# A change to a kernel

A Trainium2 kernel in raw Bass. Each change is traced through the code before it is run; then its result is given, and at the end why.

## The inputs

From the reference program:

~~~python
kernel_name = 'mk_gnn_resnorm_d2_gnn_r64_40e1db'
~~~

The reference program's inputs, by name, type and shape:

~~~text
x: float32 [100000, 32]
src: int32 [25000]
dst: int32 [25000]
edge_attr_3: float32 [25000, 3]
edge_weight: float32 [25000]
edge_weight1: float32 [25000, 1]
L0_gnn_W1: float32 [96, 32]
L0_gnn_b1: float32 [32]
L0_gnn_W2: float32 [32, 32]
L0_gnn_b2: float32 [32]
L0_gnn_W3: float32 [32, 32]
L0_gnn_b3: float32 [32]
L0_gnn_W4: float32 [32, 32]
L0_gnn_b4: float32 [32]
L1_gnn_w1: float32 [1, 64]
L1_gnn_b1: float32 [64]
L1_gnn_w2: float32 [64, 384]
L1_gnn_b2: float32 [384]
~~~

## The kernel

This version passes the check below. Parts that the changes do not touch are left out, as marked.

~~~python
from contextlib import ExitStack
from math import sqrt
import concourse.bass as bass
from concourse import mybir
F32 = mybir.dt.float32
BF16 = mybir.dt.bfloat16
I32 = mybir.dt.int32
ALU = mybir.AluOpType
ACT = mybir.ActivationFunctionType
AX_X = mybir.AxisListType.X
P = 128
N, E, D = 100000, 25000, 32
J = 4
WIN = P * J
NW = -(-N // WIN)
NPAD = NW * WIN
NT = -(-E // P)
HT = NT // 2
QT = NT // 4
LO = 64
G = 4
NG = NT // G
NB = NW // G
BC = G * P
BURST, LINED = 8, 7
U = 7
NU = NT // U
UP = (U + 1) // 2
ROW = P + 8
PAD_NODE = N + P
OTHER = 1 << 17
FAR = float(1 << 40)
EPS = 1e-5
HID, RC = 64, 384
IN_RANGE = "a prefix sum of counts that add up to the number of rows"
assert NT == NW and NG * G == NT and NB == NG and 2 * HT == NT and NG % 7 == 0
assert PAD_NODE + NT * P - E <= NPAD <= OTHER and NPAD * P < 1 << 24
C_00 = 0.25
C_10 = sqrt(3.0 / 32.0)
C_11_0 = sqrt(1.0 / 32.0)
C_11_1 = sqrt(3.0 / 64.0)
C_11_2 = 0.375
def wait(eng, sem, value):
    if value > 0:
        eng.wait_ge(sem, value)
def act_copy(act, out, in_):
    return act.activation(out, in_, ACT.Copy)
class Count:
    def __init__(self, sem):
        self.sem, self.n = sem, 0
    def up(self, instruction):
        instruction.then_inc(self.sem, 1)
        self.n += 1
def staged(stages, n):
    for s in range(n + len(stages) - 1):
        for k in reversed(range(len(stages))):
            if stages[k] and 0 <= s - k < n:
                stages[k](s - k)
def gnn_kernel(nc, x, x_t, dst, src, ea, ew, ew1, w0, b0, rwc, rwb, out):
    def dram(name, shape):
        return nc.dram_tensor(name, shape, F32, kind="Internal").ap()
    def windows(a):
        return a.rearrange("(w p j) f -> p w (j f)", p=P, j=J)
    out_w = windows(out)
    x1_d = dram("x1_d", (NPAD, D))
    x1_w = windows(x1_d)
    ew_d = dram("ew_d", (NT, P))
    placed = [dram(f"placed{c}", (NT + 1, P, ROW)) for c in range(2)]
    with ExitStack() as ctx:
        def sb(name, shape, dt=F32):
            return ctx.enter_context(nc.sbuf_tensor(name, shape, dt))
        def scope():
            stack = ExitStack()
            return stack, lambda name, shape, dt=F32: stack.enter_context(nc.sbuf_tensor(name, shape, dt))
        def sem(name):
            return ctx.enter_context(nc.semaphore(name))
        def ring(make, name, n, *a):
            return [make(f"{name}{h}", *a) for h in range(n)]
        early, sb_e = scope()
        oh = sb_e("oh", [P, NT, NW], BF16)
        cnt_sb = sb_e("cnt_sb", [QT, 4, NW], BF16)
        cum = sb_e("cum", [LO + QT, 2, 2 * NW], BF16)
        pick = sb_e("pick", [LO + QT, QT], BF16)
        under = sb_e("under", [QT, LO + QT], BF16)
        upto = sb_e("upto", [QT, LO + QT], BF16)
        esel = sb_e("esel", [P, 2 * QT - 1], BF16)
        tot_sb = sb_e("tot_sb", [HT, 2, P])
        ubig = sb_e("ubig", [HT, 2, NW])
        lower = sb_e("lower", [P, P], BF16)
        every = sb_e("every", [P, P], BF16)
        ones = sb_e("ones", [HT, P])
        cmp_sb = sb_e("cmp_sb", [HT, 2, NT])
        startc = sb_e("startc", [HT, 2])
        start_ci = sb_e("start_ci", [HT, 2], I32)
        junk = ring(sb_e, "junk", 4, [P, NW])
        start_f = sb_e("start_f", [1, NW])
        start_i = sb_e("start_i", [1, NW], I32)
        vectors, sb_v = scope()
        relsq = sb_v("relsq", [P, NT, 3])
        rsum = sb_v("rsum", [P, NT])
        rnorm = sb_v("rnorm", [P, NT])
        rinv = sb_v("rinv", [P, NT])
        iota_i = sb_v("iota_i", [P, NW], I32)
        vectors.close()
        rw_raw = sb_e("rw_raw", [P, RC])
        rw_t = sb_e("rw_t", [P, 8, 8])
        rb_raw = sb_e("rb_raw", [P, RC])
        rb = sb_e("rb", [P, 16, 24])
        rb_h = sb_e("rb_h", [P, 16, 24], BF16)
        half = sb_e("half", [P, 1])
        piece = sb_e("piece", [P, 3])
        early.close()
        res = sb("res", [P, NW, P])
        rec = sb("rec", [P, NT, 8])
        src_i = sb("src_i", [P, NT], I32)
        jm = sb("jm", [P, NT, J])
        iota = sb("iota", [P, NW])
        w128 = sb("w128", [P, NW])
        wxb = sb("wxb", [P, 2, NT])
        wx_i = sb("wx_i", [1, 2, NT], I32)
        t0_i = sb("t0_i", [1, 2, NW], I32)
# ... lines 122 to 143 left out
        ordered, sb_o = scope()
        lined = ring(sb_o, "lined", LINED, [P, G, D])
        other_i = sb_o("other_i", [P, NT], I32)
        size = sb_o("size", [P, NT])
        near = sb_o("near", [P, NT])
        whole_i = sb_o("whole_i", [P, NT], I32)
        row_i = sb_o("row_i", [P, NT], I32)
        part_f = sb_o("part_f", [P, 2, NT])
        bit = sb_o("bit", [P, 2, NT])
        kqs = sb_o("kqs", [P, NT])
        wjs = sb_o("wjs", [P, NT, J])
        ordered.close()
        walks, sb_w = scope()
        pw = ring(sb_w, "pw", 6, [P, G, ROW])
        woh = ring(sb_w, "woh", 4, [P, G, P])
        xin = ring(sb_w, "xin", 4, [P, BC])
        scatters, sb1 = scope()
        key_i = sb1("key_i", [P, 2, NT], I32)
        pos_i = sb1("pos_i", [P, 2, NT], I32)
        wj = sb1("wj", [P, NT, J])
        p_i = sb1("p_i", [P, NT], I32)
        bit_i = sb1("bit_i", [P, 2, NT], I32)
        bit_f = sb1("bit_f", [P, 2, NT])
        other_f = sb1("other_f", [P, NT])
        pcol_i = sb1("pcol_i", [P, 1], I32)
        pcol = sb1("pcol", [P, 1])
        gat = sb1("gat", [P, NT, D])
        pay = ring(sb1, "pay", 4, [P, G, ROW])
        xt = ring(sb1, "xt", 2, [P, P])
        w_f = sb1("w_f", [P, 2, NT])
        kq_f = sb1("kq_f", [P, NT])
        j_f = sb1("j_f", [P, 2, NT])
        key_t = sb1("key_t", [P, 2, NT], I32)
        ew_c = sb1("ew_c", [P, NT])
        ew1_c = sb1("ew1_c", [P, NT])
        rel = sb1("rel", [P, NT, 3])
        pos_f = sb1("pos_f", [P, 2, NT])
        src_j = sb1("src_j", [P, NT], I32)
        zrow = sb1("zrow", [P, ROW])
        scatters.close()
        mlp, sb2 = scope()
        ewt = sb2("ewt", [HT, 2, P])
        src_n = sb2("src_n", [P, NT], I32)
        j_i = sb2("j_i", [P, NT], I32)
        j_n = sb2("j_n", [P, NT])
        hid = [ring(sb2, f"hid{n}_", 2, [P, BC]) for n in range(4)]
        hx = ring(sb2, "hx", 2, [P, BC])
        both = ring(sb2, "both", 2, [P, BC])
        ysq = ring(sb2, "ysq", 2, [P, BC])
        ssq = ring(sb2, "ssq", 2, [P, 2 * G * J])
        vps = sb2("vps", [P, 2 * G * J])
        newt = sb2("newt", [P, 2 * G * J])
        root = ring(sb2, "root", 2, [P, 2 * G * J])
        mlp.close()
        walks.close()
        layer_1, sb3 = scope()
        gat1 = ring(sb3, "gat1", 3, [P, U, D])
        arow = ring(sb3, "arow", 2, [P, UP * P])
        ht = ring(sb3, "ht", 2, [P, UP * P])
        rsb = sb3("rsb", [P, U, 16, 24])
        feat5 = ring(sb3, "feat5", 2, [P, U, 8, 5])
        fd = ring(sb3, "fd", 2, [P, U, 2, 8])
        fk = ring(sb3, "fk", 2, [P, U, 3, 2, 8])
        dprod = sb3("dprod", [P, U, 8, 3])
        kp = sb3("kp", [P, 2, U, 8, 3])
        prod = ring(sb3, "prod", 2, [P, U, 16, 40])
        rq = sb3("rq", [P, U, 8, 3])
        msg = sb3("msg", [P, U, D])
        rest = sb3("rest", [P, U, D])
        mean = sb3("mean", [P, U])
        msgc = sb3("msgc", [P, U, D])
        pay1 = ring(sb3, "pay1", 2, [P, U, P])
        oh1 = ring(sb3, "oh1", 2, [P, U, P])
        layer_1.close()
        pw4 = ring(sb, "pw4", 6, [P, G, ROW])
        kr4 = ring(sb, "kr4", 3, [P, G])
        away4 = ring(sb, "away4", 2, [P, G, P])
        oh4 = ring(sb, "oh4", 3, [P, G, P])
        sq4 = ring(sb, "sq4", 3, [P, BC])
        out4 = ring(sb, "out4", 3, [P, BC])
        ssq4 = ring(sb, "ssq4", 2, [P, 4 * G * J])
        root4 = ring(sb, "root4", 2, [P, 4 * G * J])
        vps4 = sb("vps4", [P, 4 * G * J])
        newt4 = sb("newt4", [P, 4 * G * J])
        psum = [ctx.enter_context(nc.psum_tensor(f"bank{n}", [P, 512], F32)) for n in range(8)]
        s_key, s_eld, s_wld, s_dummy = sem("s_key"), sem("s_eld"), sem("s_wld"), sem("s_dummy")
        s_iota, s_zero, s_fill, s_const = sem("s_iota"), sem("s_zero"), sem("s_fill"), sem("s_const")
        s_rsum, s_norm, s_rec, s_wj = sem("s_rsum"), sem("s_norm"), sem("s_rec"), sem("s_wj")
        s_dve = sem("s_dve")
        s_oh, s_cnt, s_cnt_sb, s_tot, s_tot_sb = sem("s_oh"), sem("s_cnt"), sem("s_cnt_sb"), sem("s_tot"), sem("s_tot_sb")
        s_start, s_low, s_base, s_base_sb, s_cmp, s_wx, s_step = sem("s_start"), sem("s_low"), sem("s_base"), sem("s_base_sb"), sem("s_cmp"), sem("s_wx"), sem("s_step")
        s_rank, s_pos, s_pos_i = sem("s_rank"), sem("s_pos"), sem("s_pos_i")
        s_split, s_rt, s_sel, s_dist, s_tile, s_perm = sem("s_split"), sem("s_rt"), sem("s_sel"), sem("s_dist"), sem("s_tile"), sem("s_perm")
        s_begin, s_past, s_size = sem("s_begin"), sem("s_past"), sem("s_size")
        s_other, s_order = sem("s_other"), sem("s_order")
        s_lined, s_gat = ring(sem, "s_lined", LINED + 1), sem("s_gat")
        s_turned, s_xt, s_proj, s_pay, s_meta = sem("s_turned"), sem("s_xt"), sem("s_proj"), sem("s_pay"), sem("s_meta")
        s_store, s_place = ring(sem, "s_store", 4), ring(sem, "s_place", 4)
        s_pw, s_xin, s_woh, s_wmm, s_add = ring(sem, "s_pw", 6), ring(sem, "s_xin", 4), sem("s_woh"), sem("s_wmm"), sem("s_add")
        s_res, s_back, s_kr = sem("s_res"), sem("s_back"), sem("s_kr")
        s_apart, s_away, s_hot = sem("s_apart"), sem("s_away"), sem("s_hot")
        s_ewt, s_ewt_sb, s_ewd = sem("s_ewt"), sem("s_ewt_sb"), sem("s_ewd")
        m_mm = ring(sem, "m_mm", 5)
        m_act = ring(sem, "m_act", 4)
        m_sum, m_hx, m_sq, m_ssq, m_root, m_x1 = sem("m_sum"), sem("m_hx"), sem("m_sq"), sem("m_ssq"), sem("m_root"), sem("m_x1")
        m_st, s_rw, s_rwld, s_spare = sem("m_st"), sem("s_rw"), sem("s_rwld"), sem("s_spare")
        c_gat, c_arow, c_pst, c_away, c_oh = ring(sem, "c_gat", 3), ring(sem, "c_arow", 2), ring(sem, "c_pst", 2), sem("c_away"), sem("c_oh")
        c_feat, c_kp, c_fk, c_ht, c_r, c_rsb = sem("c_feat"), sem("c_kp"), sem("c_fk"), sem("c_ht"), sem("c_r"), sem("c_rsb")
        c_prod, c_sum, c_scal, c_pay, c_mm, c_msg = sem("c_prod"), sem("c_sum"), sem("c_scal"), sem("c_pay"), sem("c_mm"), sem("c_msg")
        z_pw, z_kr, z_away, z_oh, z_mm = ring(sem, "z_pw", 6), sem("z_kr"), sem("z_away"), sem("z_oh"), sem("z_mm")
        z_y, z_sq, z_ssq, z_root, z_out = sem("z_y"), sem("z_sq"), sem("z_ssq"), sem("z_root"), sem("z_out")
        z_st = ring(sem, "z_st", 3)
        S_FIRST, S_EXTRA, D_EXTRA, D_FIRST = (NG * n for n in range(4))
        def pw_landed(i):
            return sum(16 * G if m // NG in (0, 3) else 16 for m in range(i % 6, i + 1, 6))
        def freed(eng, n):
            if n <= D_FIRST:
                wait(eng, s_wmm, n)
            else:
                wait(eng, m_mm[0], n - D_FIRST)
        LATE = 2
        ORDER = [(0, q) for q in range(NG - LATE)] + [(1, q) for q in range(LATE)]
        ORDER += [(0, q) for q in range(NG - LATE, NG)] + [(1, q) for q in range(LATE, NG)]
        BOTH = NG + LATE
        def at(c, q):
            return ORDER.index((c, q))
        def groups_of(c, h, i=2 * NG):
            return len([m for m in range(h, i, 4) if ORDER[m][0] == c])
        def slot_free(eng, i):
            if i >= 4:
                c = ORDER[i - 4][0]
                eng.wait_ge((s_store, s_place)[c][i % 4], (16, 16 * G)[c] * groups_of(c, i % 4, i))
        def all_stored(eng):
            for h in range(4):
                eng.wait_ge(s_store[h], 16 * groups_of(0, h))
        def all_placed(eng):
            for h in range(4):
                eng.wait_ge(s_place[h], 16 * G * groups_of(1, h))
        def added(i):
            return G * min(max(i - S_EXTRA, 0), 2 * NG)
        ADDED = added(D_FIRST)
        def batch(b):
            return res[:, G * b:G * b + G, :]
        def flat(b):
            return batch(b).rearrange("p w c -> p (w c)")
        def nodes(a):
            return a.rearrange("p (n f) -> p n f", f=D)
        def rows(b):
            return batch(b).rearrange("p w (j f) -> p (w j) f", f=D)
        def wins(a):
            return a.rearrange("p (w c) -> p w c", w=G)
        def quarter(bank, k):
            return psum[bank][:, P * k:P * k + P]
        def pair_of(n):
            return psum[n // 2 % 4][:, 0:2 * NW]
        def column(n):
            return pair_of(n)[:, NW * (n % 2):NW * (n % 2) + NW]
        def start_of(m):
            return psum[m // 2][0:LO + QT, NW * (m % 2):NW * (m % 2) + NW]
        def first_rows(sp, to, c, b, landed):
            _, tiles = nc.values_load_multi_w_load_instructions(
                t0_i[0:1, c, G * b:G * b + G], engines=[mybir.EngineType.SP], min_val=0, max_val=NT,
                skip_runtime_bounds_check_because=IN_RANGE)
            for k in range(G):
                sp.dma_start(to[:, k, :], placed[c][bass.ds(tiles[k], 1)].rearrange("t p r -> p (t r)")).then_inc(landed, 16)
        AHEAD, COUNTS, RANKS = 5, 3, 2
        HEAD = -(-(NU - AHEAD) // COUNTS)
        RANKED = HEAD + 1 + -(-NG // RANKS)
        FIRSTS, FIRST_FROM, EXTRAS = 2, 2, 2
        EXTRA_FROM = FIRST_FROM + -(-NG // FIRSTS)
        WALKED = EXTRA_FROM + -(-NG // EXTRAS) + 2
        def count_steps(q):
            return range(min(AHEAD + COUNTS * q, NU), min(AHEAD + COUNTS * (q + 1), NU))
        def rank_groups(q):
            return [NG + g for g in range(max(RANKS * (q - HEAD - 1), 0), min(max(RANKS * (q - HEAD), 0), NG))]
        def first_steps(q):
            return range(min(FIRSTS * max(q - FIRST_FROM, 0), NG), min(FIRSTS * max(q + 1 - FIRST_FROM, 0), NG))
        def extra_steps(q):
            return range(min(EXTRAS * max(q - EXTRA_FROM, 0), NG), min(EXTRAS * max(q + 1 - EXTRA_FROM, 0), NG))
        assert RANKED < NG and first_steps(EXTRA_FROM - 1).stop == NG and extra_steps(WALKED - 1).stop == NG
        WALK = (4, 5, 0, 1, 2, 3)
        BANK = [(0, 1), (2, 2), (3, 3), (4, 4)]
        HELD = [-1, 0, 0, 0]
        BACK = (5, 6, 7)
        RADIAL = (0, 1, 2, 7)
        block = ctx.enter_context(nc.Block())
        @block.sync
        def _(sp):
            sp.dma_start(key_i[:, 0, :], src).then_inc(s_key, 16)
            sp.dma_start(key_i[:, 1, :], dst).then_inc(s_key, 16)
            sp.dma_start(ew1_c[:, :], ew1).then_inc(s_eld, 16)
            sp.dma_start(ew_c[:, :], ew).then_inc(s_eld, 16)
            sp.dma_start(rel[:, :, :], ea).then_inc(s_eld, 16)
            sp.dma_start(wsl[:, :, :], w0).then_inc(s_wld, 16)
            sp.dma_start(bias[:, :], b0).then_inc(s_wld, 16)
            for h in range(2):
                sp.dma_start(rwc_sb[HID * h:HID * h + HID, :], rwc).then_inc(s_wld, 16)
            sp.wait_ge(s_zero, 1)
            for c in range(2):
                sp.dma_start(placed[c][NT], zrow[:, :]).then_inc(s_dummy, 16)
            def load_x(n):
                b = n % NB
                sp.dma_start(wins(xin[n % 4][:, :]), x_t[G * b:G * b + G].rearrange("w p q -> p w q")).then_inc(s_xin[n % 4], 16)
            sp.wait_ge(s_rec, 1)
            for h in range(2):
                sp.dma_start(rw_raw[HID * h:HID * h + HID, :], rwb[0:HID, :]).then_inc(s_rwld, 16)
                sp.dma_start(rb_raw[HID * h:HID * h + HID, :], rwb[HID:HID + 1, :].partition_broadcast(HID)).then_inc(s_rwld, 16)
            for q in range(NG):
                i = at(0, q)
                sp.wait_ge(s_pay, i + 1)
                sp.wait_ge(s_meta, i + 1)
                sp.dma_start(placed[0][G * q:G * q + G].rearrange("t p r -> p t r"), pay[i % 4][:, :, :]).then_inc(s_store[i % 4], 16)
            all_stored(sp)
            sp.wait_ge(s_step, 1)
            sp.wait_ge(s_dummy, 32)
            for b in range(NB):
                if b < 4:
                    load_x(b)
                freed(sp, b - 5)
                first_rows(sp, pw[b % 6], 0, b, s_pw[b % 6])
            def load_extra(i, c):
                g = i % NG
                freed(sp, i - 5)
                wait(sp, s_back, i - 5 - D_EXTRA)
                sp.dma_start(pw[i % 6][:, :, :], placed[c][G * g:G * g + G].rearrange("t p r -> p t r")).then_inc(s_pw[i % 6], 16)
            for i in range(S_EXTRA, S_EXTRA + NG):
                load_extra(i, 0)
            all_placed(sp)
            for i in range(D_EXTRA, D_EXTRA + NG):
                load_extra(i, 1)
            for b in range(NB):
                i = D_FIRST + b
                freed(sp, i - 5)
                wait(sp, s_back, min(i - 5 - D_EXTRA, NG))
                first_rows(sp, pw[i % 6], 1, b, s_pw[i % 6])
                if b >= 5:
                    wait(sp, m_hx, b - 8)
                    load_x(NB + b - 5)
            for b in range(NB - 5, NB):
                wait(sp, m_hx, b - 3)
                load_x(NB + b)
            sp.wait_ge(s_ewt_sb, 1)
            sp.dma_start(ew_d.rearrange("(h r) q -> r h q", h=2), ewt[:, :, :]).then_inc(s_ewd, 16)
            sp.wait_ge(m_x1, NB)
            sp.wait_ge(s_ewd, 16)
            def load_weights(g):
                h = g % 2
                wait(sp, c_ht, g - 1)
                for o in range(2):
                    n = (U + 1 - o) // 2
                    sp.dma_start(arow[h][HID * o:HID * o + HID, 0:P * n].rearrange("p (t q) -> p t q", t=n),
                                 ew_d[U * g + o:U * g + U:2, :].partition_broadcast(HID)).then_inc(c_arow[h], 16)
            def store_3(g):
                h = g % 2
                sp.wait_ge(c_pay, g + 1)
                sp.dma_start(placed[1][U * g:U * g + U, :, 0:P].rearrange("t p r -> p t r"), pay1[h][:, :, :]).then_inc(c_pst[h], 16)
            load_weights(0)
            for g in range(NU + 2):
                if g + 1 < NU:
                    load_weights(g + 1)
                if g >= 2:
                    store_3(g - 2)
            for h in range(2):
                sp.wait_ge(c_pst[h], 16 * len(range(h, NU, 2)))
            sp.wait_ge(c_mm, NU)
            for b in range(NB):
                wait(sp, z_mm, b - 5)
                first_rows(sp, pw4[b % 6], 1, b, z_pw[b % 6])
            for h in range(3):
                sp.wait_ge(z_st[h], 16 * len(range(h, NB, 3)))
        @block.gpsimd
        def _(pool):
            pool.iota(iota_i[:, :], [[1, NW]], base=0, channel_multiplier=0).then_inc(s_iota, 1)
            pool.iota(pcol_i[:, :], [[0, 1]], base=0, channel_multiplier=1).then_inc(s_iota, 1)
            pool.wait_ge(s_key, 32)
            def gather(t):
                pool.indirect_dma_start(gat[:, t, :], None, x,
                                        bass.IndirectOffsetOnAxis(ap=key_i[:, 0, t:t + 1], axis=0)).then_inc(s_gat, 16)
            def gather_lined(i):
                wait(pool, s_turned, at(0, i - LINED) + 1 if i >= LINED else 0)
                for k in range(G):
                    t = G * i + k
                    pool.indirect_dma_start(lined[i % LINED][:, k, :], None, x,
                                            bass.IndirectOffsetOnAxis(ap=other_i[:, t:t + 1], axis=0)).then_inc(s_lined[i % (LINED + 1)], 16)
            def place(q):
                i = at(1, q)
                pool.wait_ge(s_pos_i, NG + q + 1)
                pool.wait_ge(s_pay, i + 1)
                pool.wait_ge(s_meta, i + 1)
                for k in range(G):
                    t = G * q + k
                    pool.indirect_dma_start(placed[1].rearrange("t p r -> (t p) r"),
                                            bass.IndirectOffsetOnAxis(ap=pos_i[:, 1, t:t + 1], axis=0),
                                            pay[i % 4][:, k, :], None).then_inc(s_place[i % 4], 16)
            for t in range(NT):
                if 0 <= t - BURST < NU:
                    pool.wait_ge(s_oh, t - BURST + 1)
                gather(t)
            pool.wait_ge(s_other, 1)
            for i in range(NG):
                gather_lined(i)
            for q in range(NG):
                place(q)
            for g in range(NG):
                i = D_EXTRA + g
                pool.wait_ge(s_pw[i % 6], pw_landed(i))
                pool.tensor_tensor(kr[:, G * g:G * g + G], wxb[:, 1, G * g:G * g + G], pw[i % 6][:, :, P], ALU.subtract).then_inc(s_kr, 1)
                pool.tensor_copy(rec[:, G * g:G * g + G, :], pw[i % 6][:, :, P:ROW]).then_inc(s_back, 1)
            def residual_2(b):
                h = b % 2
                pool.wait_ge(m_act[3], b + 1)
                pool.wait_ge(s_xin[(NB + b) % 4], 16 * ((NB + b) // 4 + 1))
                wait(pool, m_mm[4], b - 1)
                pool.tensor_tensor(hx[h][:, :], hid[3][h][:, :], xin[(NB + b) % 4][:, :], ALU.add).then_inc(m_hx, 1)
            def store_2(b):
                pool.wait_ge(m_x1, b + 1)
                pool.dma_start(x1_w[:, G * b:G * b + G, :], batch(b)).then_inc(m_st, 16)
            staged([residual_2, None, None, None, None, store_2], NB)
            pool.wait_ge(m_st, 16 * NB)
            def gather_3(g):
                wait(pool, c_feat, g - 2)
                for k in range(U):
                    t = U * g + k
                    pool.indirect_dma_start(gat1[g % 3][:, k, :], None, x1_d,
                                            bass.IndirectOffsetOnAxis(ap=src_i[:, t:t + 1], axis=0)).then_inc(c_gat[g % 3], 16)
            for g in range(NU):
                gather_3(g)
            def scale_4(b):
                pool.wait_ge(z_root, b // 4 + 1)
                wait(pool, z_st[b % 3], 16 * (b // 3))
                r = root4[(b // 4) % 2][:, G * J * (b % 4):G * J * (b % 4) + G * J]
                pool.tensor_tensor(nodes(out4[b % 3][:, :]), rows(b), r.unsqueeze(2).broadcast_to([P, G * J, D]), ALU.mult).then_inc(z_out, 1)
            def apart_4(b):
                pool.wait_ge(z_pw[b % 6], 16 * G * (b // 6 + 1))
                wait(pool, z_away, b - 2)
                pool.tensor_tensor(kr4[b % 3][:, :], w128[:, G * b:G * b + G], pw4[b % 6][:, :, P], ALU.subtract).then_inc(z_kr, 1)
            staged([apart_4] + [None] * 9 + [scale_4], NB)
        @block.scalar
        def _(act):
            act.wait_ge(s_rsum, 1)
            act.activation(rnorm[:, :], rsum[:, :], ACT.Sqrt).then_inc(s_norm, 1)
            def sort_head(c):
                act.wait_ge(s_cnt, c + 1)
                for h in range(2):
                    ins = act_copy(act, cnt_sb[:, 2 * h:2 * h + 2, :], psum[h][0:QT, 0:2 * NW].rearrange("p (s w) -> p s w", s=2))
                ins.then_inc(s_cnt_sb, 1)
                act.wait_ge(s_tot, c + 1)
                act_copy(act, tot_sb[:, :, :], psum[4][0:HT, 0:2 * P].rearrange("p (m t) -> p m t", m=2)).then_inc(s_tot_sb, 1)
            def sort_steps(c):
                act.wait_ge(s_base, c + 1)
                act_copy(act, startc[:, :], psum[5][0:HT, 256:260].rearrange("p (c t) -> p c t", c=2)[:, :, 0])
                act_copy(act, start_f[:, :], psum[5][0:1, 0:NW]).then_inc(s_base_sb, 1)
            def whole(g):
                c, q = g // NG, g % NG
                act.wait_ge(s_pos, G * g + G)
                act_copy(act, pos_i[:, c, G * q:G * q + G], pos_f[:, c, G * q:G * q + G]).then_inc(s_pos_i, 1)
            def turned(i):
                act.wait_ge(s_turned, i + 1)
                wait(act, s_proj, i - 1)
                act_copy(act, xt[i % 2][:, :], psum[6][:, 0:P]).then_inc(s_xt, 1)
            def meta(i):
                c, q = ORDER[i]
                slot_free(act, i)
                if c == 0:
                    act_copy(act, pay[i % 4][:, :, P], kqs[:, G * q:G * q + G]).then_inc(s_meta, 1)
                else:
                    act_copy(act, pay[i % 4][:, :, P:ROW], rec[:, G * q:G * q + G, :]).then_inc(s_meta, 1)
            def columns_of(g):
                act.wait_ge(s_split, g + 1)
                wait(act, s_sel, g - 2)
                act_copy(act, rt_f[g % 3][:, :, :], rt_i[g % 2][:, :, :]).then_inc(s_rt, 1)
            def distance(g):
                act.wait_ge(s_rt, g + 1)
                wait(act, s_tile, g - 1)
                for k in range(G):
                    ins = act.activation(tile_d[g % 2][:, k, :], iota[:, :], ACT.Abs, bias=rt_f[g % 3][:, 1, k:k + 1], scale=-1.0)
                ins.then_inc(s_dist, 1)
            def tile_ones(g):
                act.wait_ge(s_dist, g + 1)
                wait(act, s_perm, G * (g - 1))
                act.activation(tile_oh[g % 2][:, :, :], tile_d[g % 2][:, :, :], ACT.Relu, bias=1.0, scale=-1.0).then_inc(s_tile, 1)
            sort_head(0)
            for s in range(NG + 3):
                if s < NG:
                    whole(s)
                if s == 0:
                    sort_steps(0)
# ... lines 531 to 552 left out
            def away_from(i):
                g = i % NG
                act.wait_ge(s_apart if i < D_EXTRA else s_kr, g + 1)
                freed(act, i - 3)
                for k in range(1, G):
                    t = G * g + k
                    ins = act.activation(woh[i % 4][:, k, :], iota[:, 0:P], ACT.Abs, bias=kr[:, t:t + 1])
                ins.then_inc(s_away, 1)
            def hot_from(i):
                act.wait_ge(s_away, i - S_EXTRA + 1)
                act.activation(woh[i % 4][:, 1:G, :], woh[i % 4][:, 1:G, :], ACT.Relu, bias=1.0, scale=-1.0).then_inc(s_hot, 1)
# ... lines 564 to 582 left out
            def tanh(n, b):
                h = b % 2
                act.wait_ge(m_mm[n] if n else m_sum, b + 1)
                if n < 3:
                    wait(act, m_mm[n + 1], b - 1)
                else:
                    wait(act, m_hx, b - 1)
                act.activation(hid[n][h][:, :], psum[BANK[n][h]][:, :] if n else both[h][:, :], ACT.Tanh, bias=bias[:, n:n + 1]).then_inc(m_act[n], 1)
            def square_2(b):
                act.wait_ge(m_mm[4], b + 1)
                wait(act, m_ssq, b - 1)
                act.activation(ysq[b % 2][:, :], psum[BACK[b % 3]][:, :], ACT.Square, scale=D ** -0.5).then_inc(m_sq, 1)
            act.wait_ge(s_add, ADDED)
            staged([None, None] + [lambda b, n=n: tanh(n, b) for n in range(4)] + [None, square_2], NB)
            def hidden_3(g):
                h = g % 2
                act.wait_ge(c_arow[h], 32 * (g // 2 + 1))
                wait(act, c_r, U * (g - 1))
                act.activation(ht[h][:, :], arow[h][:, :], ACT.Relu, bias=rwc_sb[:, 1:2], scale=rwc_sb[:, 0:1]).then_inc(c_ht, 1)
# ... lines 602 to 614 left out
            def radial_3(g):
                wait(act, c_prod, g)
                for k in range(U):
                    act.wait_ge(c_r, U * g + k + 1)
                    act_copy(act, rsb[:, k, :, :], psum[RADIAL[(U * g + k) % 4]][:, 0:RC].rearrange("p (v u) -> p v u", v=16)).then_inc(c_rsb, 1)
            def away_from_3(g):
                wait(act, c_mm, g - 1)
                for k in range(U):
                    t = U * g + k
                    ins = act.activation(oh1[g % 2][:, k, :], iota[:, 0:P], ACT.Abs, bias=kr[:, t:t + 1])
                ins.then_inc(c_away, 1)
            def hot_3(g):
                act.wait_ge(c_away, g + 1)
                act.activation(oh1[g % 2][:, :, :], oh1[g % 2][:, :, :], ACT.Relu, bias=1.0, scale=-1.0).then_inc(c_oh, 1)
            def sums_3(g):
                act.wait_ge(c_sum, g + 1)
                wait(act, c_msg, g)
                ps = psum[3 + g % 2][:, 0:40 * U].rearrange("p (t u) -> p t u", t=U)
                act_copy(act, msg[:, :, 0:8], ps[:, :, 0:8])
                act_copy(act, rest[:, :, :], ps[:, :, 8:40]).then_inc(c_scal, 1)
# ... lines 635 to 649 left out
            def square_4(b):
                act.wait_ge(z_y, b + 1)
                wait(act, z_ssq, b - 2)
                act.activation(wins(sq4[b % 3][:, :]), batch(b), ACT.Square, scale=D ** -0.5).then_inc(z_sq, 1)
            def store_4(b):
                act.wait_ge(z_out, b + 1)
                act.dma_start(out_w[:, G * b:G * b + G, :], wins(out4[b % 3][:, :])).then_inc(z_st[b % 3], 16)
            act.wait_ge(c_mm, NU)
            def away_from_4(b):
                act.wait_ge(z_kr, b + 1)
                wait(act, z_oh, b - 1)
                for k in range(G):
                    ins = act.activation(away4[b % 2][:, k, :], iota[:, 0:P], ACT.Abs, bias=kr4[b % 3][:, k:k + 1])
                ins.then_inc(z_away, 1)
            def hot_4(b):
                act.wait_ge(z_away, b + 1)
                wait(act, z_mm, b - 2)
                act.activation(oh4[b % 3][:, :, :], away4[b % 2][:, :, :], ACT.Relu, bias=1.0, scale=-1.0).then_inc(z_oh, 1)
            staged([away_from_4, hot_4, None, None, None, square_4] + [None] * 5 + [store_4], NB)
        @block.tensor
        def _(pe):
            pe.wait_ge(s_const, 1)
            def count(c, n):
                pe.wait_ge(s_oh, NU * c + n + 1)
                for pair in range(U * n // 2, U * (n + 1) // 2):
                    h, r = pair // QT, pair % QT
                    ins = pe.matmul(psum[h][0:QT, 0:2 * NW], esel[:, QT - 1 - r:2 * QT - 1 - r],
                                    oh[:, 2 * pair:2 * pair + 2, :].rearrange("p t w -> p (t w)"), start=r == 0, stop=r == QT - 1)
                if n == NU - 1:
                    ins.then_inc(s_cnt, 1)
            def sort_head(c):
                pe.wait_ge(s_cnt_sb, c + 1)
                for m in range(2):
                    for h in range(4):
                        ins = pe.matmul(psum[4][0:HT, P * m:P * m + P], cnt_sb[0:QT, h, HT * m:HT * m + HT], every[0:QT, :],
                                        start=h == 0, stop=h == 3)
                ins.then_inc(s_tot, 1)
                pe.wait_ge(s_tot_sb, c + 1)
                for n in range(4):
                    for m in range(2):
                        pe.matmul(start_of(n), tot_sb[:, m, 0:LO + QT], ubig[:, m, :], start=m == 0, stop=False)
                    for a in range(n - n % 2):
                        pe.matmul(start_of(n), every[0:QT, 0:LO + QT], cnt_sb[:, a, :], start=False, stop=False)
                    a = n - n % 2
                    pe.matmul(start_of(n), (upto if n % 2 else under)[:, :], cnt_sb[:, a, :], start=False, stop=False)
                    ins = pe.matmul(start_of(n), under[:, :], cnt_sb[:, a + 1, :], start=False, stop=True)
                ins.then_inc(s_start, 1)
            def sort_steps(c):
                for m in range(2):
                    pe.matmul(psum[5][0:1, 0:NW], tot_sb[:, m, 0:1], ubig[:, m, :], start=m == 0, stop=m == 1)
                for n in range(2):
                    for m in range(2):
                        ins = pe.matmul(psum[5][0:HT, 256 + 2 * n:258 + 2 * n], ubig[:, m, HT * n:HT * n + HT], tot_sb[:, m, 0:2],
                                        start=m == 0, stop=m == 1)
                ins.then_inc(s_base, 1)
                pe.wait_ge(s_cmp, c + 1)
                for m in range(2):
                    ins = pe.matmul(psum[4][:, 0:NT], ones[:, :], cmp_sb[:, m, :], start=m == 0, stop=m == 1)
                ins.then_inc(s_wx, 1)
            def rank(g):
                pe.wait_ge(s_low, g // NG + 1)
                for k in range(0, G, 2):
                    n, t = G * g + k, G * (g % NG) + k
                    h, r = t // 2 // QT, t // 2 % QT
                    wait(pe, s_pos, n - 6)
                    pe.matmul(pair_of(n), lower[:, :], oh[:, t:t + 2, :].rearrange("p t w -> p (t w)"), start=True, stop=False)
                    pe.matmul(pair_of(n), pick[:, r:r + 1].broadcast_to([LO + QT, P]), cum[:, h, :],
                              start=False, stop=True).then_inc(s_rank, 1)
            def permute_tiles(g):
                pe.wait_ge(s_sel, g + 1)
                pe.wait_ge(s_tile, g + 1)
                for k in range(G):
                    t = G * g + k
                    for v in range(2):
                        ins = pe.matmul(psum[4 + 2 * v][:, 0:NT], sel[g % 2][:, k, v, :], tile_oh[g % 2][:, k, :], start=t == 0, stop=t == NT - 1)
                    ins.then_inc(s_perm, 1)
            def windows_of():
                pe.wait_ge(s_past, 1)
                for m in range(2):
                    pe.matmul(psum[5][:, 0:NT], every[0:HT, :], tile_past[:, m, :], start=m == 0, stop=False)
                for m in range(2):
                    pe.matmul(psum[5][:, 0:NT], row_from[:, m, :], tile_is[:, m, :], start=False, stop=m == 1)
            def turn_rows(i):
                c, q = ORDER[i]
                if c == 0:
                    pe.wait_ge(s_lined[q % (LINED + 1)], 16 * G * (q // (LINED + 1) + 1))
                    rows_0 = lined[q % LINED][:, :, :]
                else:
                    rows_0 = gat[:, G * q:G * q + G, :]
                wait(pe, s_xt, i)
                pe.transpose(psum[6][:, 0:P], rows_0.rearrange("p t f -> p (t f)"), ident[:, :]).then_inc(s_turned, 1)
            def project(i):
                pe.wait_ge(s_xt, i + 1)
                wait(pe, s_pay, i)
                pe.matmul(psum[7][:, 0:P], xt[i % 2][:, :], wsl[:, 1 - ORDER[i][0], :], start=True, stop=True).then_inc(s_proj, 1)
            for n in range(NU):
                count(0, n)
            sort_head(0)
            rank(0)
            for s in range(NG + 4):
                if s + 1 < NG:
                    rank(s + 1)
                if s == 0:
                    sort_steps(0)
                if s == 4:
                    pe.wait_ge(s_step, 1)
                    windows_of()
                if s >= 4:
                    permute_tiles(s - 4)
            pe.wait_ge(s_wld, 64)
            pe.wait_ge(s_pos, NT)
            for n in range(AHEAD):
                count(1, n)
            pe.wait_ge(s_order, 1)
            for i in range(BOTH):
                if ORDER[i] == (1, 0):
                    pe.wait_ge(s_gat, 16 * NT)
                turn_rows(i)
                if i:
                    project(i - 1)
                for n in count_steps(i):
                    count(1, n)
                if i == HEAD:
                    sort_head(1)
                    sort_steps(1)
                for g in rank_groups(i):
                    rank(g)
            project(BOTH - 1)
            turn_rows(BOTH)
            def walk_first(b):
                pe.wait_ge(s_xin[b % 4], 16 * (b // 4 + 1))
                pe.wait_ge(s_woh, b + 1)
                wait(pe, s_res, b - 5)
                bank = WALK[b % 6]
                pe.matmul(psum[bank][:, :], wsl[:, 2, :], xin[b % 4][:, :], start=True, stop=False)
                for k in range(G):
                    ins = pe.matmul(quarter(bank, k), pw[b % 6][:, k, 0:P], woh[b % 4][:, k, :], start=False, stop=k == G - 1)
                ins.then_inc(s_wmm, 1)
            def walk_extra(i):
                bank = WALK[i % 6]
                pe.wait_ge(s_woh, i + 1)
                pe.wait_ge(s_hot, i - S_EXTRA + 1)
                wait(pe, s_add, added(i - 5))
                for k in range(G):
                    ins = pe.matmul(quarter(bank, k), pw[i % 6][:, k, 0:P], woh[i % 4][:, k, :], start=True, stop=True)
                ins.then_inc(s_wmm, 1)
            pe.wait_ge(s_step, 2)
            pe.wait_ge(s_pos, 2 * NT)
            for q in range(WALKED):
                i = BOTH + q
                if i < 2 * NG:
                    project(i)
                if i + 1 < 2 * NG:
                    turn_rows(i + 1)
                for b in first_steps(q):
                    walk_first(b)
                for g in extra_steps(q - 1):
                    if g == 0:
                        pe.wait_ge(s_res, NB)
                    walk_extra(S_EXTRA + g)
            for i in range(D_EXTRA, D_EXTRA + NG):
                walk_extra(i)
            pe.wait_ge(s_back, NG)
            pe.wait_ge(s_xt, 2 * NG)
            for h in range(2):
                ins = pe.transpose(psum[6][0:HT, P * h:P * h + P], rec[:, HT * h:HT * h + HT, 2], ident[:, :])
            ins.then_inc(s_ewt, 1)
            def turn(b):
                h = b % 2
                i = D_FIRST + b
                pe.wait_ge(s_woh, i + 1)
                wait(pe, m_sum, b - 1)
                for k in range(G):
                    ins = pe.matmul(quarter(BANK[0][h], k), pw[i % 6][:, k, 0:P], woh[i % 4][:, k, :], start=True, stop=True)
                ins.then_inc(m_mm[0], 1)
            def layer(n, b):
                h = b % 2
                pe.wait_ge(m_act[n - 1], b + 1)
                wait(pe, m_act[n], b + HELD[n])
                pe.matmul(psum[BANK[n][h]][:, :], wsl[:, 2 + n, :], hid[n - 1][h][:, :], start=True, stop=True).then_inc(m_mm[n], 1)
            def back(b):
                h = b % 2
                pe.wait_ge(m_hx, b + 1)
                if b == 1:
                    pe.wait_ge(s_ewt_sb, 1)
                wait(pe, m_x1, b - 2)
                for k in range(G):
                    ins = pe.matmul(quarter(BACK[b % 3], k), hx[h][:, P * k:P * k + P], centre[:, :], start=True, stop=True)
                ins.then_inc(m_mm[4], 1)
            pe.wait_ge(s_add, ADDED)
            staged([turn, None, None] + [lambda b, n=n: layer(n, b) for n in range(1, 4)] + [None, back], NB)
            pe.wait_ge(s_rw, 1)
            pe.wait_ge(m_x1, NB)
            def radial(g):
                pe.wait_ge(c_ht, g + 1)
                for k in range(0, U, 2):
                    pair = [(U * g + k + o, HID * o) for o in range(min(2, U - k))]
                    for n, r in pair:
                        wait(pe, c_rsb, n - 3)
                        pe.matmul(psum[RADIAL[n % 4]][:, 0:RC], unit[r:r + HID, :], rb3[r:r + HID, :, :].rearrange("p a b -> p (a b)"),
                                  start=True, stop=False)
                    for n, r in pair:
                        pe.matmul(psum[RADIAL[n % 4]][:, 0:RC], ht[g % 2][r:r + HID, P * (k // 2):P * (k // 2) + P],
                                  rw[r:r + HID, :, :].rearrange("p a b -> p (a b)"), start=False, stop=True).then_inc(c_r, 1)
            def sums(g):
                pe.wait_ge(c_prod, g + 1)
                wait(pe, c_scal, g - 1)
                for v in range(16):
                    ins = pe.matmul(psum[3 + g % 2][:, 0:40 * U].rearrange("p (t u) -> p t u", t=U), ident[:, :], prod[g % 2][:, :, v, :],
                                    start=v == 0, stop=v == 15)
                ins.then_inc(c_sum, 1)
            def extras(g):
                pe.wait_ge(c_oh, g + 1)
                pe.wait_ge(c_pay, g + 1)
                wait(pe, s_add, ADDED + U * g)
                for k in range(U):
                    ins = pe.matmul(quarter(5 + k // G, k % G), oh1[g % 2][:, k, :], pay1[g % 2][:, k, :], start=True, stop=True)
                ins.then_inc(c_mm, 1)
# ... lines 868 to 884 left out
        def _(dve):
            fill = Count(s_fill)
            chain = Count(s_dve)
            def done(ch):
                dve.wait_ge(ch.sem, ch.n)
# ... lines 890 to 917 left out
            dve.wait_ge(s_key, 32)
            chain.up(dve.tensor_scalar(key_t[:, :, :], key_i[:, :, :], 9, None, ALU.logical_shift_right))
            done(chain)
            chain.up(dve.tensor_copy(w_f[:, :, :], key_t[:, :, :]))
            done(chain)
            def ones_of(c, n):
                ts = slice(U * n, U * n + U)
                dve.tensor_tensor(oh[:, ts, :], iota[:, :].unsqueeze(1).broadcast_to([P, U, NW]),
                                  w_f[:, c, ts].unsqueeze(2).broadcast_to([P, U, NW]), ALU.is_equal).then_inc(s_oh, 1)
            def sort_starts(c):
                dve.wait_ge(s_start, c + 1)
                for h in range(2):
                    chain.up(dve.tensor_copy(cum[:, h, :], psum[h][0:LO + QT, 0:2 * NW]))
                done(chain)
                for h in range(2):
                    ins = dve.tensor_tensor(cum[LO:LO + QT, h, :], psum[h][LO:LO + QT, 0:2 * NW], cum[LO:LO + QT, h, :], ALU.subtract)
                ins.then_inc(s_low, 1)
# ... lines 935 to 946 left out
            def place(g):
                for k in range(G):
                    c, t, n = g // NG, G * (g % NG) + k, G * g + k
                    dve.wait_ge(s_rank, n // 2 + 1)
                    wait(dve, s_pos, n - 3)
                    dve.scalar_tensor_tensor(out=junk[n % 4][:, :], in0=iota[:, :], scalar=w_f[:, c, t:t + 1], in1=column(n),
                                             op0=ALU.is_equal, op1=ALU.mult, accum_out=pos_f[:, c, t:t + 1]).then_inc(s_pos, 1)
            def payload(i):
                c, q = ORDER[i]
                dve.wait_ge(s_proj, i + 1)
                slot_free(dve, i)
                ps = psum[7][:, 0:P].rearrange("p (t f) -> p t f", t=G)
                dve.tensor_tensor(pay[i % 4][:, :, 0:P].rearrange("p t (j f) -> p t j f", j=J),
                                  ps.unsqueeze(2).broadcast_to([P, G, J, D]),
                                  (wj if c else wjs)[:, G * q:G * q + G, :].unsqueeze(3).broadcast_to([P, G, J, D]), ALU.mult).then_inc(s_pay, 1)
            for n in range(NU):
                ones_of(0, n)
            chain.up(dve.tensor_scalar(key_t[:, :, :], key_i[:, :, :], 2, None, ALU.logical_shift_right))
            done(chain)
            chain.up(dve.tensor_copy(kq_f[:, :], key_t[:, 1, :]))
            chain.up(dve.tensor_scalar(p_i[:, :], key_t[:, 0, :], P - 1, None, ALU.bitwise_and))
            chain.up(dve.tensor_copy(other_f[:, :], key_i[:, 1, :]))
            done(chain)
            chain.up(dve.tensor_scalar(key_t[:, :, :], key_i[:, :, :], 3, None, ALU.bitwise_and))
            for n in range(2):
                chain.up(dve.tensor_scalar(bit_i[:, n, :], key_i[:, 0, :], 1 << n, None, ALU.bitwise_and))
            chain.up(dve.scalar_tensor_tensor(out=val[:, :], in0=p_i[:, :], scalar=float(OTHER), in1=other_f[:, :], op0=ALU.mult, op1=ALU.add))
            done(chain)
# ... lines 975 to 998 left out
            dve.tensor_copy(rec[:, :, 2], ew_c[:, :])
            chain.up(dve.tensor_copy(src_j[:, :], key_i[:, 0, :]))
            done(chain)
            dve.scalar_tensor_tensor(out=rec[:, :, 1], in0=src_j[:, :], scalar=float(J), in1=j_f[:, 1, :],
# ... lines 1003 to 1005 left out
            def split(g):
                dve.wait_ge(s_pos_i, g + 1)
                wait(dve, s_rt, g - 1)
                dve.tensor_scalar(rt_i[g % 2][:, 0, :], pos_i[:, 0, G * g:G * g + G], P - 1, None, ALU.bitwise_and)
                dve.tensor_scalar(rt_i[g % 2][:, 1, :], pos_i[:, 0, G * g:G * g + G], 7, None, ALU.logical_shift_right).then_inc(s_split, 1)
            def select(g):
                dve.wait_ge(s_rt, g + 1)
                for k in range(G):
                    t = G * g + k
                    wait(dve, s_perm, t - 2 * G + 1)
                    for v, values in enumerate((val, ew1_c)):
                        ins = dve.tensor_scalar(sel[g % 2][:, k, v, :], iota[:, 0:P], rt_f[g % 3][:, 0, k:k + 1], values[:, t:t + 1], ALU.is_equal, ALU.mult)
                ins.then_inc(s_sel, 1)
# ... lines 1019 to 1112 left out
            def hot_extra(i, c):
                g = i % NG
                ts = slice(G * g + 1, G * g + G)
                dve.wait_ge(s_pw[i % 6], pw_landed(i))
                if c == 0:
                    dve.tensor_tensor(kr[:, ts], wxb[:, c, ts], pw[i % 6][:, 1:G, P], ALU.subtract).then_inc(s_apart, 1)
                freed(dve, i - 3)
                dve.tensor_scalar(woh[i % 4][:, 0, :], iota[:, 0:P], wxb[:, c, G * g:G * g + 1], pw[i % 6][:, 0, P:P + 1],
                                  ALU.add, ALU.is_equal).then_inc(s_woh, 1)
            def hot_first(i):
                dve.wait_ge(s_pw[i % 6], pw_landed(i))
                freed(dve, i - 3)
                for k in range(G):
                    ins = dve.tensor_scalar(woh[i % 4][:, k, :], iota[:, 0:P], float(P * (G * (i % NG) + k)), pw[i % 6][:, k, P:P + 1],
                                            ALU.add, ALU.is_equal)
                ins.then_inc(s_woh, 1)
            add = Count(s_add)
            def add_tiles(bank, t0, n, c):
                _, to = nc.values_load_multi_w_load_instructions(
                    wx_i[0:1, c, t0:t0 + n], engines=[mybir.EngineType.DVE], min_val=0, max_val=NW - 1,
                    skip_runtime_bounds_check_because=IN_RANGE)
                for k in range(n):
                    into = res[:, bass.ds(to[k], 1), :].rearrange("p o c -> p (o c)")
                    wait(dve, add.sem, add.n)
                    add.up(dve.tensor_tensor(into, into, quarter(bank + k // G, k % G), ALU.add))
            def add_extra(i, c):
                dve.wait_ge(s_wmm, i + 1)
                add_tiles(WALK[i % 6], G * (i % NG), G, c)
# ... lines 1141 to 1177 left out
            def scale_2(b):
                r = root[(b // 2) % 2][:, G * J * (b % 2):G * J * (b % 2) + G * J]
                dve.tensor_tensor(rows(b), nodes(psum[BACK[b % 3]][:, :]), r.unsqueeze(2).broadcast_to([P, G * J, D]), ALU.mult).then_inc(m_x1, 1)
            def norm_2(b):
                pair, o = b // 2, G * J * (b % 2)
                dve.wait_ge(m_sq, b + 1)
                dve.tensor_reduce(ssq[pair % 2][:, o:o + G * J], nodes(ysq[b % 2][:, :]), AX_X, ALU.add).then_inc(m_ssq, 1)
                if b % 2 or b == NB - 1:
                    n = o + G * J
                    dve.wait_ge(m_ssq, b + 1)
                    newton(vps[:, 0:n], root[pair % 2][:, 0:n], newt[:, 0:n], ssq[pair % 2][:, 0:n], m_root)
                    dve.wait_ge(m_root, pair + 1)
                    for a in range(2 * pair, b + 1):
                        scale_2(a)
            def sum_2(b):
                h = b % 2
                dve.wait_ge(m_mm[0], b + 1)
                wait(dve, m_act[0], b - 1)
                dve.tensor_tensor(both[h][:, :], psum[BANK[0][h]][:, :], flat(b), ALU.add).then_inc(m_sum, 1)
# ... lines 1197 to 1207 left out
                def along(a):
                    return rec[:, U * g:U * g + U, 3 + a:6 + a].unsqueeze(2).broadcast_to([P, U, 8, 3])
# ... lines 1210 to 1217 left out
            def products_3(g):
                h = g % 2
                dve.wait_ge(c_fk, g + 1)
                dve.wait_ge(c_rsb, U * (g + 1))
                wait(dve, c_sum, g - 1)
                dve.tensor_tensor(prod[h][:, :, :, 0:16], rsb[:, :, :, 0:16],
                                  fd[h][:, :, :, :].rearrange("p t a v -> p t (a v)").unsqueeze(3).broadcast_to([P, U, 16, 16]), ALU.mult)
                for i in range(3):
                    ins = dve.tensor_tensor(prod[h][:, :, :, 16 + 8 * i:24 + 8 * i], rsb[:, :, :, 16:24],
                                            fk[h][:, :, i, :, :].rearrange("p t a v -> p t (a v)").unsqueeze(3).broadcast_to([P, U, 16, 8]), ALU.mult)
                ins.then_inc(c_prod, 1)
# ... lines 1229 to 1247 left out
            def extras_3(g):
                dve.wait_ge(c_mm, g + 1)
                add_tiles(5, U * g, U, 1)
# ... lines 1251 to 1261 left out
            def add_4(b):
                dve.wait_ge(z_mm, b + 1)
                done(add)
                dve.tensor_tensor(batch(b), batch(b), wins(psum[b % 4][:, :]), ALU.add).then_inc(z_y, 1)
            def norm_4(b):
                four, o = b // 4, G * J * (b % 4)
                dve.wait_ge(z_sq, b + 1)
                dve.tensor_reduce(ssq4[four % 2][:, o:o + G * J], nodes(sq4[b % 3][:, :]), AX_X, ALU.add).then_inc(z_ssq, 1)
                if b % 4 == 3 or b == NB - 1:
                    n = o + G * J
                    dve.wait_ge(z_ssq, b + 1)
                    wait(dve, z_out, 4 * (four - 1))
                    newton(vps4[:, 0:n], root4[four % 2][:, 0:n], newt4[:, 0:n], ssq4[four % 2][:, 0:n], z_root)
            staged([add_4, None, None, norm_4], NB)
_INS = ["x", "src", "dst", "edge_attr_3", "edge_weight", "edge_weight1",
        "L0_gnn_W1", "L0_gnn_b1", "L0_gnn_W2", "L0_gnn_b2", "L0_gnn_W3", "L0_gnn_b3", "L0_gnn_W4", "L0_gnn_b4",
        "L1_gnn_w1", "L1_gnn_b1", "L1_gnn_w2", "L1_gnn_b2"]
def kernel(**inputs):
# ... lines 1280 to 1284 left out
    def columns(v, fill):
        v = np.concatenate([v, fill.astype(v.dtype)])
        return v.reshape((NT, P) + v.shape[1:]).swapaxes(0, 1)
    def diagonal(w):
        out = np.zeros((P, P), w.dtype)
        for j in range(J):
            out[D * j:D * j + D, D * j:D * j + D] = w
        return out
# ... lines 1293 to 1295 left out
    arrays = {
# ... lines 1297 to 1302 left out
        "ew1": columns(a["edge_weight1"].reshape(-1), np.zeros(more)),
        "w0": np.stack([diagonal(w) for w in (w1[0:D], w1[D:2 * D], w1[2 * D:3 * D], a["L0_gnn_W2"], a["L0_gnn_W3"], a["L0_gnn_W4"])], axis=1),
        "b0": np.stack([np.tile(a[f"L0_gnn_b{n}"].reshape(-1), J) for n in range(1, 5)], axis=1),
        "rwc": np.stack([a["L1_gnn_w1"].reshape(-1), a["L1_gnn_b1"].reshape(-1)], axis=1),
        "rwb": np.concatenate([a["L1_gnn_w2"], a["L1_gnn_b2"].reshape(1, -1)]),
    }
    nc = bacc.Bacc("TRN2", target_bir_lowering=False, num_devices=1)
    arrays = {f"in_{n}": np.ascontiguousarray(v) for n, v in arrays.items()}
    args = [nc.dram_tensor(n, v.shape, mybir.dt.from_np(v.dtype), kind="ExternalInput").ap() for n, v in arrays.items()]
    out = nc.dram_tensor("out", (NPAD, D), F32, kind="ExternalOutput").ap()
# ... lines 1313 to 1316 left out
~~~

## The check

Each version is built for the chip and then run in the instruction-level simulator with its race detector on. The run must end, and the outputs must be finite and agree with the reference within bounds. A version can fail by a data race, a semaphore race, a deadlock, NaN or inf, wrong values, a read of memory that it has not written, or a refusal by the build. The simulator fills memory that was never written with NaN and refuses most reads of bytes that still belong to an earlier tile.

## Change 1, to the kernel above

~~~diff
--- before.py
+++ after.py
@@ -23,6 +23,7 @@
 NB = NW // G
 BC = G * P
 BURST, LINED = 8, 7
+IN_FLIGHT = 3
 U = 7
 NU = NT // U
 UP = (U + 1) // 2
@@ -417,12 +418,16 @@
             pool.iota(pcol_i[:, :], [[0, 1]], base=0, channel_multiplier=1).then_inc(s_iota, 1)
             pool.wait_ge(s_key, 32)
             def gather(t):
+                wait(pool, s_gat, 16 * (t - IN_FLIGHT + 1))
                 pool.indirect_dma_start(gat[:, t, :], None, x,
                                         bass.IndirectOffsetOnAxis(ap=key_i[:, 0, t:t + 1], axis=0)).then_inc(s_gat, 16)
             def gather_lined(i):
                 wait(pool, s_turned, at(0, i - LINED) + 1 if i >= LINED else 0)
                 for k in range(G):
                     t = G * i + k
+                    if t >= IN_FLIGHT:
+                        m, r = (t - IN_FLIGHT) // G, (t - IN_FLIGHT) % G
+                        pool.wait_ge(s_lined[m % (LINED + 1)], 16 * (G * (m // (LINED + 1)) + r + 1))
                     pool.indirect_dma_start(lined[i % LINED][:, k, :], None, x,
                                             bass.IndirectOffsetOnAxis(ap=other_i[:, t:t + 1], axis=0)).then_inc(s_lined[i % (LINED + 1)], 16)
             def place(q):
@@ -432,6 +437,10 @@
                 pool.wait_ge(s_meta, i + 1)
                 for k in range(G):
                     t = G * q + k
+                    if t >= IN_FLIGHT:
+                        m, r = (t - IN_FLIGHT) // G, (t - IN_FLIGHT) % G
+                        h = at(1, m) % 4
+                        pool.wait_ge(s_place[h], 16 * (G * groups_of(1, h, at(1, m)) + r + 1))
                     pool.indirect_dma_start(placed[1].rearrange("t p r -> (t p) r"),
                                             bass.IndirectOffsetOnAxis(ap=pos_i[:, 1, t:t + 1], axis=0),
                                             pay[i % 4][:, k, :], None).then_inc(s_place[i % 4], 16)
~~~

### Trace

1. The diff, hunk by hunk.
- Constants: `IN_FLIGHT = 3`. No buffer or shape.
- `gather(t)`: a Pool wait on `s_gat` at `16 * (t - IN_FLIGHT + 1)` before each indirect DMA into `gat[:, t, :]`.
- `gather_lined(i)`: from t = 3, a Pool wait on `s_lined[m % 8]` before each indirect DMA into `lined[i % 7]`.
- `place(q)`: from t = 3, a Pool wait on `s_place[h]` before each indirect DMA from `pay[i % 4]` into `placed[1]`.
No PSUM bank, tile, shape or address changes.

2. Numbers. N = 100000 and WIN = 512 give NW = 196; E = 25000 gives NT = 196. G = 4 gives NG = 49; U = 7 gives NU = 28. `ORDER` holds (0,0..46) at 0..46, (1,0),(1,1) at 47,48, (0,47),(0,48) at 49,50, and (1,2..48) at 51..97.

3. Can any new wait ask for more than has been issued, and so hang?
- `gather`: t = 2 asks 0 and is skipped by `wait`; t = 3 asks 16 with 48 issued; t = 100 asks 1568 with 1600 issued; t = 195 asks 3088 with 3120 issued.
- `gather_lined`: t = 3 gives m = 0, r = 0, `s_lined[0]` at 16, with three DMAs issued on it. t = 4 gives m = 0, r = 1, value 32, with 64 issued. t = 35 (i = 8, k = 3) gives m = 8, r = 0, `s_lined[0]` at 16 * (4 + 0 + 1) = 80, with 64 + 48 issued. The last, t = 195, gives m = 48, r = 0, `s_lined[0]` at 16 * 25 = 400, with 432 issued.
- `place`: t = 3 gives m = 0, h = 47 % 4 = 3, no earlier group, value 16 with 48 issued. t = 8 (q = 2) gives m = 1, r = 1, h = 48 % 4 = 0, value 32 with 64 issued. t = 195 gives m = 48, h = 97 % 4 = 1, with r = 0; `groups_of` counts the earlier groups of that slot, and three DMAs of group 48 are issued beyond them.
Every target lies below what Pool itself issued earlier, so none of these waits can hang.

4. Which increments can meet the wait at t = 3 in `gather`? The increment is `.then_inc(s_gat, 16)` on every gather, all on one semaphore. When Pool reaches `wait(pool, s_gat, 16)`, DMAs 0, 1 and 2 have been issued and nothing earlier waited for any of them. All three can raise `s_gat`. The intended meaning is that DMA 0 has landed.
The Trainium skill's DMA page says SWDGE posts a +1 from each of the 16 engines as that engine finishes, that completion is not ordered between DMAs of one queue, and that two DMAs in flight on one semaphore can fill each other's count. So 16 may be DMA 1 alone, or 6 + 5 + 5 from the three. Pool's issue order does not settle this.

5. Does another line order them? The `BURST` wait in the loop, `pool.wait_ge(s_oh, t - BURST + 1)`, begins at t = 8 and concerns DVE's one-hots, not the gathers. The only other printed wait on `s_gat` is TensorE's `pe.wait_ge(s_gat, 16 * NT)`, at 3136, which needs all 196 gathers and is unambiguous. Nothing closes the question at t = 3. In the middle, t = 100 waits for 1568; even if gathers 0..96 finished, the reachable total is 1600 and the last 32 may come in any mix of 97, 98 and 99. The ambiguity recurs to t = 195.

6. Is the unchanged use of these semaphores of the same kind? `turn_rows` waits `16 * G * (q // (LINED + 1) + 1)`, the total of a whole group. Group i + 8 needs the turn of i + 1 through `s_turned`, after TensorE already waited for group i, so no later increment can stand in. `slot_free` asks whole groups on `s_place[i % 4]`, and the next user of the slot needs `s_pay` after that wait. These are full counts; most of the new ones are partial counts.

7. `gather_lined`: at t = 3, `s_lined[0]` at 16 may be met by k = 0, 1 or 2 of group 0. At t = 4, 32 may be met by any of four. Same fault. `place`: at t = 3, `s_place[3]` at 16 has three unordered scatters behind it. Same fault, later.

8. Do the early passages break data? `gat[:, t, :]` is a distinct column per t, read after 3136. `lined` reuse still has the `s_turned` wait, and `pay` reuse still has `slot_free`. The new waits guard no bytes; a premature passage only lets more DMAs fly. No data race or wrong value follows, and the waits are ordinary Pool instructions.

9. Weighing: no hang, no changed data ordering, no illegal operand. The certain fault is the partial-count wait on a semaphore shared by three DMAs in flight, met first in `gather(3)` on `s_gat` at 16, and present on every schedule because nothing orders those completions. The race detector should report a semaphore race there. The remaining doubt is whether it treats completions of one Pool queue as ordered, which the Trainium skill denies.

Verdict before the run: it fails with a semaphore race (chance of passing: 8 in 100).

### Result

The version failed with a semaphore race.

~~~text
SemaphoreRace: Pool (I-5174) waits for semaphore $147 s_gat >= 16, which can be met by Pool (I-5165) (incremented it to 16) and also by Pool (I-5171) (incremented it to 48): on hardware the wait may pass after either.
~~~

## Trying a fix

Step 4 found this fault: I-5174 is the wait of `gather(3)` on `s_gat` at 16, met at 16 by I-5165 or at 48 by I-5171. Step 7 names the same slip on `s_lined` and `s_place`. Each wait must count every increment already issued on its semaphore.

~~~diff
--- before.py
+++ after.py
@@ -419,5 +419,6 @@
             pool.wait_ge(s_key, 32)
             def gather(t):
-                wait(pool, s_gat, 16 * (t - IN_FLIGHT + 1))
+                if t % IN_FLIGHT == 0:
+                    wait(pool, s_gat, 16 * t)
                 pool.indirect_dma_start(gat[:, t, :], None, x,
                                         bass.IndirectOffsetOnAxis(ap=key_i[:, 0, t:t + 1], axis=0)).then_inc(s_gat, 16)
@@ -426,6 +427,6 @@
                 for k in range(G):
                     t = G * i + k
-                    if t >= IN_FLIGHT:
-                        m, r = (t - IN_FLIGHT) // G, (t - IN_FLIGHT) % G
+                    if t and k % IN_FLIGHT == 0:
+                        m, r = (t - 1) // G, (t - 1) % G
                         pool.wait_ge(s_lined[m % (LINED + 1)], 16 * (G * (m // (LINED + 1)) + r + 1))
                     pool.indirect_dma_start(lined[i % LINED][:, k, :], None, x,
@@ -438,6 +439,6 @@
                 for k in range(G):
                     t = G * q + k
-                    if t >= IN_FLIGHT:
-                        m, r = (t - IN_FLIGHT) // G, (t - IN_FLIGHT) % G
+                    if t and k % IN_FLIGHT == 0:
+                        m, r = (t - 1) // G, (t - 1) % G
                         h = at(1, m) % 4
                         pool.wait_ge(s_place[h], 16 * (G * groups_of(1, h, at(1, m)) + r + 1))
~~~

`gather(3)` now waits for 48, all that has been issued. `gather_lined` and `place` wait for the whole previous group at k = 0 and for three DMAs at k = 3, so each loop keeps at most three of its own in flight. Later increments are issued after the wait. No target exceeds the issued count, and no semaphore or buffer is added. The remaining risk is an interaction in a left-out line. Chance of passing: 93 in 100.

The patched version passed the check.

The run confirms that the three rewritten waits pass the check together; neither the `s_lined` nor the `s_place` hunk was tested alone, and the patched version was not run on a chip. The patch cures the fault and keeps the bound in each loop, but it over-orders: it drains all the DMAs of the loop at each wait, and only one is in flight after each k = 3, where change 1 meant a sliding window of three. "Each wait must count every increment already issued" is too strong: an uncounted increment ordered after the counted ones is safe.

## Why change 1 failed

For a wait for at least a count, an increment left uncounted is harmless when it is ordered after the wait or after the increments counted. The Trainium skill's DMA page denies such order here: the 16 engines of a DMA finish independently, so DMAs in flight can fill each other's count.

Before the change the printed waits on these three semaphores were all full counts, such as `pe.wait_ge(s_gat, 16 * NT)`.

On a chip the wait may also pass early, but it guards no bytes: `gat` is read only after that TensorE wait, and `lined` and `pay` keep their own full-count waits. Only the throttle would be loose (not run).

The trace in hindsight. The forecast before the change was run was right. Step 4 decided it: three gathers in flight on `s_gat` can meet the wait for 16, which the message confirms. Its "16 may be DMA 1 alone" goes too far: all 16 engines post for each of these DMAs, and an engine's increment lands only after that engine's earlier writes, so it takes a mix such as its 6 + 5 + 5 to reach 16 before DMA 0 has landed.

Step 5 is false in "the last 32 may come in any mix of 97, 98 and 99": gathers 0..96 give 1552, so the wait for 1568 lacks 16, and 48 are in flight up to 1600. Step 3 is slightly false in "Every target lies below": at t = 6 in `gather_lined` the target on `s_lined[0]` is 64, equal to the 64 issued on it. Its conclusion that none can hang still holds, since targets lie at or below what was issued.

The open doubt of step 9 is settled for this wait: in judging it, the checker does not treat the completions of these gathers on one Pool queue as ordered. The second and third faults of step 7, in `gather_lined` and `place`, were not reached by the message; the patched version turns those waits into full counts.

To carry over. When a wait asks for a partial count on a semaphore shared by several DMAs in flight, check that each uncounted increment is ordered after the wait or after the increments counted; a full count of everything issued on that semaphore is unambiguous when every later increment is ordered after the wait.
